# A change to a kernel

A Trainium2 kernel in Tile for eight cores. Each change is traced through the code before it is run; then its result is given, and at the end why.

## The inputs

From the reference program:

~~~python
kernel_name = 'mk_conv_seq_d2_conv_nchw128_r2_251faa'
~~~

The reference program's inputs, by name, type and shape, before any split over the cores:

~~~text
x: bfloat16 [8, 64, 64, 64]
L0_conv_k_td: bfloat16 [9, 64, 64]
L0_conv_k_dt: bfloat16 [9, 64, 64]
L0_conv_k_lr: bfloat16 [9, 64, 64]
L0_conv_k_rl: bfloat16 [9, 64, 64]
L1_conv_w_fc1: bfloat16 [16, 64]
L1_conv_ln1_w: bfloat16 [16]
L1_conv_ln1_b: bfloat16 [16]
L1_conv_w_fc2: bfloat16 [1600, 16]
L1_conv_ln2_w: bfloat16 [64]
L1_conv_ln2_b: bfloat16 [64]
L1_conv_w_expand: bfloat16 [256, 64]
L1_conv_w_shrink: bfloat16 [64, 256]
L1_conv_grn_gamma: bfloat16 [256]
L1_conv_grn_beta: bfloat16 [256]
~~~

## The kernel

This version passes the check below.

~~~python
import contextlib
from concourse import bass, mybir
from concourse.libnrt import PhysicalAddress, get_dma_mask_from_physical, logical_to_physical_core_id
from concourse.masks import make_identity
F32 = mybir.dt.float32
BF = mybir.dt.bfloat16
ALU = mybir.AluOpType
ACT = mybir.ActivationFunctionType
AX = mybir.AxisListType
CHUNKS = [(256 * j, 256) for j in range(8)]
ORDER = """
A.0.0.0 A.0.0.1 A.0.0.2 A.0.1.0 A.0.1.1 A.0.1.2 Bz.0 A.1.0.0 A.1.0.1 A.1.0.2 A.1.1.0 A.1.1.1 A.1.1.2 Bs.0 Cz.0 Cs.0 u2.0
ve.0 A.2.0.0 Bz.1 A.2.0.1 mx.0 A.2.0.2 pw.0 A.2.1.0 Bs.1 Cz.1 A.2.1.1 Cs.1 A.2.1.2 D.0 u2.1 A.3.0.0 Bz.2 ve.1 A.3.0.1
zn.0 mx.1 A.3.0.2 pw.1 A.3.1.0 A.3.1.1 Cz.2 A.3.1.2 Bz.3 Bs.2 Cs.2 u2.2 ve.2 E.0.0 E.0.1 D.1 GE.0.0 mx.2 GE.0.1 A.4.0.0
A.4.0.1 Cz.3 A.4.0.2 Bs.3 zn.1 Cs.3 A.4.1.0 Sd.0.0.2 A.4.1.1 u2.3 pw.2 Sp.0.1.3 A.4.1.2 E.1.0 ve.3 Sa.0.0.2 Sd.0.1.3
Bz.4 Bs.4 D.2 E.1.1 Cz.4 Cs.4 H.2 GE.1.0 zn.2 mx.3 Sr.0.1.3 u2.4 pw.3 E.2.0 ve.4 GE.1.1 D.3 mx.4 Sd.1.0.0 zn.3 pw.4
E.2.1 GE.2.0 Sp.2.0.5 D.4 E.3.0 H.2 GE.2.1 E.3.1 GE.3.0 GE.3.1 Sd.1.1.0 zn.4 E.4.0 GE.4.0 Sd.2.1.0 E.4.1 Sp.3.1.5 GE.4.1
Sr.2.0.5 Sd.4.0.0 Sd.3.0.2 Sr.3.1.5 Sa.3.0.2 Sa.4.1.1
"""
def input_shard_spec():
    return {"x": (("core_a", "core_b", "hbm"), None, None, None)}
def route(src_rank, arm):
    base = arm.logical - arm.logical % 8
    s = logical_to_physical_core_id(base + src_rank, arm.node_id_4, trn_type="TRN2")
    d = logical_to_physical_core_id(base, arm.node_id_4, trn_type="TRN2")
    return get_dma_mask_from_physical(s, d), PhysicalAddress.from_phys(d, node_id=arm.node_id_4)
def kernel(tc, ins, outs):
    nc = tc.nc
    ins = {k: v[tuple(slice(None) for _ in v.shape)] for k, v in ins.items()}
    out = outs[0][tuple(slice(None) for _ in range(4))]
    x = ins["x"]
    xf = x.rearrange("b c h w -> (b c) (h w)")
    with tc.sbuf_pool(name="main", bufs=1) as P, contextlib.ExitStack() as scope:
        O = P.tile([128, 2048], BF, name="O")
        every = P.tile([128, 7 * 2048], BF, name="every")
        raw = P.tile([128, 4096], BF, name="raw")
        Y = P.tile([128, 64, 36], BF, name="Y")
        Z = P.tile([128, 68, 36], BF, name="Z")
        R = P.tile([128, 32, 64], BF, name="R")
        Q = P.tile([128, 2, 34, 36], BF, name="Q")
        W = {}
        kn = ["L0_conv_k_td", "L0_conv_k_dt", "L0_conv_k_lr", "L0_conv_k_rl"]
        for n in kn:
            W[n] = P.tile([128, 5, 128], BF, name="W" + n)
        def load_w(n, e0, e1):
            k = ins[n].rearrange("t i o -> i t o")
            w = W[n][:].rearrange("p d (e o) -> p (d e) o", e=2)
            e0.dma_start(out=w[0:64, 0:9, :], in_=k)
            e1.dma_start(out=w[64:128, 1:10, :], in_=k)
        def load_x(h0, h1, e0, e1):
            e0.dma_start(out=raw[64:128, h0 * 64:h1 * 64], in_=xf[:, h0 * 64:h1 * 64])
            e1.dma_start(out=raw[0:64, h0 * 64:h1 * 64 - 1], in_=xf[:, h0 * 64 + 1:h1 * 64])
        load_w(kn[0], nc.sync, nc.sync)
        load_x(0, 8, nc.scalar, nc.scalar)
        for n in kn:
            nc.vector.memset(W[n][0:64, 4, 64:128], 0.0)
            nc.vector.memset(W[n][64:128, 0, 0:64], 0.0)
        nc.vector.memset(Y[:, :, 0:2], 0.0)
        nc.vector.memset(Y[:, :, 34:36], 0.0)
        load_x(8, 64, nc.sync, nc.scalar)
        nc.gpsimd.memset(Z[:, 2:66, 0:2], 0.0)
        nc.gpsimd.memset(Z[:, 2:66, 34:36], 0.0)
        nc.gpsimd.memset(Z[:, 0:2, :], 0.0)
        nc.gpsimd.memset(Z[:, 66:68, :], 0.0)
        nc.gpsimd.memset(Q[:, :, 0, :], 0.0)
        nc.gpsimd.memset(Q[:, :, 33, :], 0.0)
        fc1 = P.tile([16, 128], BF, name="fc1")
        fst = P.tile([125, 13, 16], BF, name="fst")
        ln1 = P.tile([16, 2], BF, name="ln1")
        ln2 = P.tile([64, 2], BF, name="ln2")
        wex = P.tile([128, 2, 64], BF, name="wex")
        wsh = P.tile([64, 256], BF, name="wsh")
        grn = P.tile([128, 2, 2], BF, name="grn")
        load_w(kn[1], nc.sync, nc.sync)
        f2 = ins["L1_conv_w_fc2"]
        nc.sync.dma_start(out=fst[:, 0:12, :], in_=f2[0:1500].rearrange("(i p) r -> p i r", p=125))
        nc.sync.dma_start(out=fst[0:100, 12, :], in_=f2[1500:1600])
        nc.sync.dma_start(out=wex[:], in_=ins["L1_conv_w_expand"].rearrange("(g p) c -> p g c", p=128))
        nc.sync.dma_start(out=wsh[:], in_=ins["L1_conv_w_shrink"])
        for p in range(2):
            nc.sync.dma_start(out=fc1[:, 64 * p:64 * p + 64], in_=ins["L1_conv_w_fc1"])
        for i, n in enumerate(["L1_conv_ln1_w", "L1_conv_ln1_b"]):
            nc.sync.dma_start(out=ln1[:, i:i + 1], in_=ins[n].rearrange("(c a) -> c a", a=1))
        for i, n in enumerate(["L1_conv_ln2_w", "L1_conv_ln2_b"]):
            nc.sync.dma_start(out=ln2[:, i:i + 1], in_=ins[n].rearrange("(c a) -> c a", a=1))
        for i, n in enumerate(["L1_conv_grn_gamma", "L1_conv_grn_beta"]):
            nc.sync.dma_start(out=grn[:, i, :], in_=ins[n].rearrange("(g c) -> c g", g=2))
        for n in kn[2:]:
            load_w(n, nc.sync, nc.sync)
        ident = P.tile([128, 128], BF, name="ident")
        m32 = P.tile([128, 32], BF, name="m32")
        c16 = P.tile([16, 16], BF, name="c16")
        rep = P.tile([16, 128], BF, name="rep")
        selq = P.tile([128, 4], BF, name="selq")
        bmask = P.tile([128, 128], BF, name="bmask")
        b0m = P.tile([128, 128], BF, name="b0m")
        b1m = P.tile([128, 128], BF, name="b1m")
        ones = P.tile([128, 128], F32, name="ones")
        mhalf = P.tile([128, 8], F32, name="mhalf")
        phalf = P.tile([128, 2], F32, name="phalf")
        f1c = P.tile([128, 128], F32, name="f1c")
        lnr = P.tile([128, 2], F32, name="lnr")
        fcr = P.tile([125, 13, 128], BF, name="fcr")
        Tp = P.tile([128, 64, 7, 7], BF, name="Tp")
        F = P.tile([128, 2, 3, 3, 128], BF, name="F")
        ln2f = P.tile([64, 1], F32, name="ln2f")
        mh = P.tile([64, 2, 128], BF, name="mh")
        weS = P.tile([64, 256], BF, name="weS")
        weT = P.tile([64, 256], BF, name="weT")
        weZ = P.tile([128, 2, 2, 256], BF, name="weZ")
        wsT = P.tile([128, 2, 128], BF, name="wsT")
        be = P.tile([128, 2], F32, name="be")
        bs = P.tile([128, 1], F32, name="bs")
        gam = P.tile([128, 2], F32, name="gam")
        wsg = P.tile([128, 2, 64], BF, name="wsg")
        mean4 = P.tile([128, 128], BF, name="mean4")
        onesb = P.tile([128, 128], BF, name="onesb")
        half = P.tile([128, 1], F32, name="half")
        warm = P.tile([128, 1], BF, name="warm")
        eps = P.tile([128, 1], F32, name="eps")
        nc.gpsimd.memset(eps[:], 1e-6)
        colsum = P.tile([128, 64], F32, name="colsum")
        psum01 = P.tile([128, 1], F32, name="psum01")
        make_identity(nc, ident[:])
        nc.gpsimd.tensor_add(m32[:], ident[:, 0:32], ident[:, 32:64])
        nc.gpsimd.tensor_add(m32[:], m32[:], ident[:, 64:96])
        nc.gpsimd.tensor_add(m32[:], m32[:], ident[:, 96:128])
        nc.gpsimd.tensor_scalar(c16[:], ident[0:16, 0:16], -1.0 / 16, 1.0 / 4096, ALU.add, ALU.mult)
        for t, v in ((selq, 0.0), (bmask, 0.0), (rep, 0.0), (ones, 1.0 / 64), (mean4, 1.0 / 256), (onesb, 1.0 / 64), (half, 0.5e-6), (mhalf, -0.5), (phalf, 0.5), (f1c, 0.0), (fcr, 0.0), (Tp, 0.0), (F, 0.0), (weZ, 0.0)):
            nc.gpsimd.memset(t[:], v)
        for k in range(4):
            s = slice(32 * k, 32 * k + 32)
            nc.gpsimd.memset(selq[s, k:k + 1], 1.0 / 64)
            nc.gpsimd.memset(bmask[s, s], 1.0)
            nc.gpsimd.tensor_copy(rep[:, 32 * k:32 * k + 16], ident[0:16, 0:16])
        for h in range(2):
            nc.gpsimd.tensor_scalar(
                mh[:, h, :].rearrange("p (k c) -> p k c", c=32),
                ident[0:64, 32 * h:32 * h + 32].rearrange("p (k c) -> p k c", k=1).to_broadcast([64, 4, 32]), -1.0 / 64, None, ALU.add)
        def prep(PP):
            for k in range(4):
                nc.gpsimd.tensor_copy(fcr[:, 0:12, 32 * k:32 * k + 16], fst[:, 0:12, :])
                nc.gpsimd.tensor_copy(fcr[0:100, 12, 32 * k:32 * k + 16], fst[0:100, 12, :])
                yield
            t1 = PP.tile([128, 512], F32, name="t1", tag="t")
            nc.tensor.matmul(t1[:, 0:16], fc1[:], c16[:], start=True, stop=True)
            for k in range(4):
                nc.scalar.copy(f1c[:, 32 * k:32 * k + 16], t1[:, 0:16])
            yield
            t1b = PP.tile([128, 512], F32, name="t1b", tag="t")
            nc.tensor.matmul(t1b[:, 0:2], rep[:], ln1[:], start=True, stop=True)
            nc.scalar.copy(lnr[:], t1b[:, 0:2])
            yield
            nc.gpsimd.tensor_scalar(b0m[:], bmask[:], lnr[:, 0:1], None, ALU.mult)
            nc.gpsimd.tensor_scalar(b1m[:], bmask[:], lnr[:, 1:2], None, ALU.mult)
            yield
            for k in range(4):
                tt = PP.tile([128, 512], F32, name="tt", tag="t")
                blocks = range(4 * k, min(4 * k + 4, 13))
                for j in blocks:
                    rows = 125 if j < 12 else 100
                    nc.tensor.matmul(tt[:, 125 * (j - 4 * k):125 * (j - 4 * k) + rows], fcr[0:rows, j, :], ident[0:rows, 0:rows], start=True, stop=True)
                    yield
                nch = 20 if k < 3 else 4
                nc.scalar.copy(Tp[:, 20 * k:20 * k + nch, 1:6, 1:6], tt[:, 0:25 * nch].rearrange("p (c a b) -> p c a b", a=5, b=5))
                yield
            for g in range(2):
                t2 = PP.tile([128, 512], F32, name="t2", tag="t")
                nc.tensor.matmul(t2[0:64, 0:128], wex[:, g, :], ident[:], start=True, stop=True)
                nc.scalar.copy(weT[:, 128 * g:128 * g + 128], t2[0:64, 0:128])
                yield
                t3 = PP.tile([128, 512], F32, name="t3", tag="t")
                nc.tensor.matmul(t3[:, 0:64], wsh[:, 128 * g:128 * g + 128], ident[0:64, 0:64], start=True, stop=True)
                nc.scalar.copy(wsT[:, g, 0:64], t3[:, 0:64])
                nc.scalar.copy(wsT[:, g, 64:128], t3[:, 0:64])
                yield
            nc.scalar.copy(ln2f[:], ln2[:, 0:1])
            nc.scalar.mul(weS[:], weT[:], ln2f[:])
            t4 = PP.tile([128, 512], F32, name="t4", tag="t")
            for g in range(2):
                nc.tensor.matmul(t4[:, g:g + 1], weT[:, 128 * g:128 * g + 128], ln2[:, 1:2], start=True, stop=True)
            nc.scalar.copy(be[:], t4[:, 0:2])
            nc.gpsimd.tensor_copy(gam[:], grn[:, 0, :])
            for g in range(2):
                nc.scalar.mul(wsg[:, g, :], wsT[:, g, 0:64], gam[:, g:g + 1])
            yield
            t5 = PP.tile([128, 512], F32, name="t5", tag="t")
            for g in range(2):
                nc.tensor.matmul(t5[:, 0:1], wsT[:, g, :], grn[:, 1, g:g + 1], start=(g == 0), stop=(g == 1))
            nc.scalar.copy(bs[:], t5[:, 0:1])
            yield
            for h in range(2):
                t6 = PP.tile([128, 512], F32, name="t6", tag="t")
                nc.tensor.matmul(t6[:, 0:256], mh[:, h, :], weS[:], start=True, stop=True)
                for k in range(4):
                    s = slice(32 * k, 32 * k + 32)
                    nc.scalar.copy(weZ[s, k & 1, h, :], t6[s, 0:256])
                    yield
            for k in range(4):
                ph, pw = k >> 1, k & 1
                s = slice(32 * k, 32 * k + 32)
                for dw in range(3):
                    for ow in range(2):
                        b = 2 * (dw - 1) + pw - ow + 2
                        if not 0 <= b <= 4:
                            continue
                        for h in range(2):
                            eng = nc.gpsimd.tensor_copy if h else nc.scalar.copy
                            for oh in range(2):
                                a = 2 * (0 - 1) + ph - oh + 2
                                eng(F[s, h, dw, :, 64 * oh + 32 * ow:64 * oh + 32 * ow + 32],
                                    Tp[s, 32 * h:32 * h + 32, a + 1:a + 6:2, b + 1].rearrange("p c d -> p d c"))
                        yield
            nc.scalar.activation(warm[:], ones[:, 0:1], ACT.Sqrt)
            yield
        hsq = P.tile([128, 1], BF, name="hsq")
        hv = P.tile([128, 1], F32, name="hv")
        L0 = P.tile([128, 128], BF, name="L0")
        L1 = P.tile([128, 128], BF, name="L1")
        epv = P.tile([128, 1], F32, name="epv")
        wc = P.tile([128, 2, 3, 3, 128], BF, name="wc")
        G = P.tile([128, 2, 64, 64], BF, name="G")
        ss = P.tile([128, 2, 10], F32, name="ss")
        nc.gpsimd.memset(ss[:], 0.0)
        with tc.psum_pool(name="pv", bufs=1) as PV:
            hp = PV.tile([128, 16], F32, name="hp", tag="v")
            wps = PV.tile([128, 512], F32, name="wps", tag="rp")
            def junk():
                nc.tensor.matmul(wps[:], W[kn[3]][:, 2, :], Z[:, 2:18, 2:34], start=True, stop=True)
            with tc.psum_pool(name="pscan", bufs=4) as PS, tc.psum_pool(name="pprep", bufs=2) as PP, tc.sbuf_pool(name="kscan", bufs=2) as KS:
                def keep(n, prev, reps=12):
                    nc.tensor.matmul(wps[:, 0:32 * reps], W[n][:, 2, :], prev[:, 2:34].rearrange("p (a m) -> p a m", a=1).to_broadcast([128, reps, 32]), start=True, stop=True)
                def step(n, prev, new, cur, rev, acc=None, split=None):
                    ps = PS.tile([128, 32], F32, name="ps")
                    order = list(range(5))
                    if rev:
                        order = order[::-1]
                    for i, d in enumerate(order):
                        nc.tensor.matmul(ps[:], W[n][:, d, :], prev[:, d:d + 32], start=(i == 0), stop=(i == 4))
                    keep(n, prev)
                    if split is not None:
                        for pw in range(2):
                            s = slice(64 * (1 - pw), 64 * (1 - pw) + 64)
                            nc.vector.scalar_tensor_tensor(out=split[pw], in0=ps[s, :], scalar=0.0, in1=cur[s, :], op0=ALU.max, op1=ALU.add)
                        return
                    kw = {} if acc is None else {"accum_out": acc}
                    nc.vector.scalar_tensor_tensor(out=new, in0=ps[:], scalar=0.0, in1=cur, op0=ALU.max, op1=ALU.add, **kw)
                def rawrow(h):
                    return raw[:, h * 64:h * 64 + 64:2]
                todo = prep(PP)
                for pw in range(2):
                    nc.vector.tensor_copy(Y[64 * (1 - pw):64 * (1 - pw) + 64, 0, 2:34], raw[64:128, pw:64:2])
                k = 0
                for h in range(1, 64):
                    step(kn[0], Y[:, h - 1, :], Y[:, h, 2:34], rawrow(h), k & 1)
                    k += 1
                    if h >= 36:
                        next(todo, None)
                def rephase(h):
                    q, m = h & 1, h >> 1
                    for pw in range(2):
                        dst = Z[64 * (1 - q):64 * (1 - q) + 64, 2 + pw:66:2, 2 + m]
                        src = Y[64 * (1 - pw):64 * (1 - pw) + 64, h, 2:34]
                        if pw == q:
                            nc.scalar.copy(dst, src)
                        else:
                            nc.gpsimd.tensor_copy(dst, src)
                rephase(63)
                for h in range(62, -1, -1):
                    direct_z = [Z[64:128, 2 + pw:66:2, 2] for pw in range(2)] if h == 0 else None
                    step(kn[1], Y[:, h + 1, :], Y[:, h, 2:34], Y[:, h, 2:34], k & 1, split=direct_z)
                    k += 1
                    if h:
                        rephase(h)
                cc = scope.enter_context(tc.collective(replica_groups=[list(range(8))], shared_outs=[every[:]], sems=len(CHUNKS)))
                for w in range(1, 64):
                    step(kn[2], Z[:, 1 + w, :], Z[:, 2 + w, 2:34], Z[:, 2 + w, 2:34], k & 1)
                    k += 1
                    next(todo, None)
                for _ in todo:
                    pass
                Rv = R[:].rearrange("p (m e) w -> p e m w", e=2)
                def column(w):
                    if w >= 2:
                        j = KS.tile([128, 32], BF, name="j")
                        nc.scalar.activation(j[:], Z[:, 2 + w, 2:34], ACT.Copy, accum_out=colsum[:, w:w + 1])
                    for b in range(2):
                        for q in range(2):
                            hf = 1 - q
                            dst = Rv[64 * b:64 * b + 64, q, :, w]
                            src = Z[64 * hf:64 * hf + 64, 2 + w, 2 + 16 * b:18 + 16 * b]
                            if b == hf:
                                nc.scalar.copy(dst, src)
                            else:
                                nc.gpsimd.tensor_copy(dst, src)
                column(63)
                for w in range(62, -1, -1):
                    step(kn[3], Z[:, 3 + w, :], Z[:, 2 + w, 2:34], Z[:, 2 + w, 2:34], k & 1, colsum[:, w:w + 1] if w < 2 else None)
                    k += 1
                    if w == 1:
                        nc.vector.tensor_reduce(out=psum01[:], in_=colsum[:, 1:64], axis=AX.X, op=ALU.add)
                    if w >= 1:
                        column(w)
                    if w % 16 == 0:
                        for kb in range(4):
                            ph, pw = kb >> 1, kb & 1
                            for h in range(2):
                                s0 = 64 * (1 - ph) + 32 * h
                                nc.sync.dma_start(out=Q[32 * kb:32 * kb + 32, h, 1 + w // 2:9 + w // 2, :], in_=Z[s0:s0 + 32, 2 + w + pw:18 + w:2, :])
            ms = scope.enter_context(contextlib.ExitStack())
            ms.enter_context(tc.manual_schedule(engines={mybir.EngineType.PE, mybir.EngineType.Activation, mybir.EngineType.DVE, mybir.EngineType.Pool}))
            for i, c in enumerate((psum01[:], colsum[:, 0:1])):
                nc.tensor.matmul(hp[:, 0:1], f1c[:], c, start=(i == 0), stop=(i == 1))
            with tc.psum_pool(name="pz", bufs=2) as PZ, tc.psum_pool(name="pe", bufs=2) as PE_, tc.sbuf_pool(name="wk", bufs=4) as K:
                vp = PZ.tile([128, 2, 256], F32, name="z")
                junk()
                nc.scalar.activation(hsq[:], hp[:, 0:1], ACT.Square)
                nc.vector.tensor_scalar(L0[:], b0m[:], hp[:, 0:1], None, ALU.mult)
                nc.tensor.matmul(vp[:, 0, 0:1], onesb[:], hsq[:], start=True, stop=True)
                junk()
                nc.scalar.activation(hv[:], vp[:, 0, 0:1], ACT.Sqrt, bias=eps[:])
                nc.scalar.activation(warm[:], be[:, 0:1], ACT.Gelu)
                nc.vector.tensor_scalar(L1[:], b1m[:], hv[:], None, ALU.mult)
                parts = [(24, 8), (16, 8), (8, 8), (4, 4), (0, 4)]
                T = [{} for _ in parts]
                def A(k, h, dw):
                    q, nw = parts[k]
                    n = 32 * nw
                    t = T[k]
                    if (h, dw) == (0, 0):
                        t["z"] = PZ.tile([128, 2, 256], F32, name="z")
                    for dh in range(3):
                        nc.tensor.matmul(t["z"][:, h, 0:n].rearrange("p (w m) -> p w m", m=32), wc[:, h, dw, dh, :],
                                         Q[:, h, q + dw:q + dw + nw, 1 + dh:33 + dh], start=(dw == 0 and dh == 0), stop=(dw == 2 and dh == 2))
                def Bz(k):
                    n = 32 * parts[k][1]
                    t = T[k]
                    t["zc"] = K.tile([128, 2, 256], BF, name="zc")
                    nc.scalar.copy(t["zc"][:, :, 0:n], t["z"][:, :, 0:n])
                def Bs(k):
                    n = 32 * parts[k][1]
                    t = T[k]
                    t["sq"] = K.tile([128, 2, 256], BF, name="sq")
                    zc = t["zc"][:, :, 0:n]
                    nc.vector.tensor_mul(t["sq"][:, :, 0:n], zc, zc)
                def stat(k, i, d):
                    v = T[k]["v"]
                    for b in range(parts[k][1] // 4):
                        for h in range(2):
                            nc.tensor.matmul(v[:, i, 4 * b:4 * b + 4], d[:, h, 128 * b:128 * b + 128], selq[:], start=(h == 0), stop=(h == 1))
                def Cz(k):
                    T[k]["v"] = PV.tile([128, 2, 8], F32, name="v", tag="v")
                    stat(k, 1, T[k]["zc"])
                def Cs(k):
                    stat(k, 0, T[k]["sq"])
                def u2(k):
                    t = T[k]
                    t["u2"] = K.tile([128, 8], F32, name="u2")
                    m = parts[k][1]
                    nc.scalar.activation(t["u2"][:, 0:m], t["v"][:, 1, 0:m], ACT.Square)
                def ve(k):
                    t = T[k]
                    t["ve"] = K.tile([128, 8], F32, name="ve")
                    m = parts[k][1]
                    nc.vector.scalar_tensor_tensor(out=t["ve"][:, 0:m], in0=t["v"][:, 0, 0:m], scalar=1.0, in1=t["u2"][:, 0:m], op0=ALU.mult, op1=ALU.subtract)
                def mx(k):
                    t = T[k]
                    m = parts[k][1]
                    nc.gpsimd.tensor_scalar(t["ve"][:, 0:m], t["ve"][:, 0:m], 0.0, epv[:], ALU.max, ALU.add)
                def pw(k):
                    t = T[k]
                    m = parts[k][1]
                    t["rs"] = K.tile([128, 8], BF, name="rs")
                    nc.gpsimd.tensor_tensor(t["rs"][:, 0:m], t["ve"][:, 0:m], mhalf[:, 0:m], ALU.pow)
                def D(k):
                    t = T[k]
                    n = 32 * parts[k][1]
                    rs = t["rs"]
                    rp = PV.tile([128, 256], F32, name="rp", tag="rp")
                    for b in range(n // 128):
                        for j in range(4):
                            nc.tensor.matmul(rp[32 * j:32 * j + 32, 128 * b:128 * b + 128], rs[:, 4 * b + j:4 * b + j + 1].to_broadcast([128, 32]), ident[:], start=True, stop=True)
                    t["rp"] = rp
                def zn(k):
                    t = T[k]
                    n = 32 * parts[k][1]
                    rp = t["rp"]
                    t["zn"] = K.tile([128, 2, 256], BF, name="zn")
                    nc.vector.tensor_mul(t["zn"][:, :, 0:n], rp[:, 0:n].rearrange("p (h f) -> p h f", h=1).to_broadcast([128, 2, n]), t["zc"][:, :, 0:n])
                def E(k, g):
                    t = T[k]
                    nw = parts[k][1]
                    n = 32 * nw
                    t[g] = PE_.tile([128, 2, 512], F32, name="e", tag="e")
                    ev = t[g][:, :, 0:2 * n].rearrange("p h (m w e) -> p h e w m", e=2, w=nw)
                    for pw in range(2):
                        for h in range(2):
                            for ph in range(2):
                                s = slice(64 * ph, 64 * ph + 64)
                                nc.tensor.matmul(ev[:, ph, pw], weZ[s, pw, h, 128 * g:128 * g + 128], t["zn"][s, h, 0:n], start=(h == 0), stop=(h == 1))
                def ws(k):
                    q, nw = parts[k]
                    return slice(2 * q, 2 * q + 2 * nw)
                def GE(k, g):
                    nw = parts[k][1]
                    gv = G[:, g, :, ws(k)].rearrange("p (m e) w -> p e m w", e=2)
                    nc.scalar.activation(gv, T[k][g][:, :, 0:64 * nw].rearrange("p e (m w) -> p e m w", w=2 * nw), ACT.Gelu, bias=be[:, g:g + 1])
                def sums(k, g, m):
                    n = 2 * parts[k][1]
                    first = {0: "d", 1: "a", 2: "d", 3: "d", 4: "a", 5: "p"}[m]
                    if m in (0, 1, 5):
                        todo = [(first, slice(0, 64), k)]
                    else:
                        todo = [(first, slice(0, 32), k), ({2: "a", 3: "p", 4: "p"}[m], slice(32, 64), 5 + k)]
                    return n, {e: (hs, ss[:, g, j:j + 1]) for e, hs, j in todo}
                def Sd(k, g, m):
                    n, w = sums(k, g, m)
                    hs, acc = w["d"]
                    gw = G[:, g, hs, ws(k)]
                    jk = K.tile([128, 64, 16], BF, name="jkd")
                    nc.vector.tensor_tensor_reduce(out=jk[:, hs, 0:n], in0=gw, in1=gw, scale=1.0, scalar=0.0, op0=ALU.mult, op1=ALU.add, accum_out=acc)
                def Sa(k, g, m):
                    n, w = sums(k, g, m)
                    hs, acc = w["a"]
                    jk = K.tile([128, 64, 16], BF, name="jka")
                    nc.scalar.activation(jk[:, hs, 0:n], G[:, g, hs, ws(k)], ACT.Square, accum_out=acc)
                def Sp(k, g, m):
                    n, w = sums(k, g, m)
                    hs, acc = w["p"]
                    c = hs.stop - hs.start
                    T[k]["p", g] = K.tile([128, 1024], BF, name="jkp")
                    gw = G[:, g, hs, ws(k)]
                    nc.gpsimd.tensor_mul(T[k]["p", g][:, 0:c * n].rearrange("p (h w) -> p h w", w=n), gw, gw)
                def Sr(k, g, m):
                    n, w = sums(k, g, m)
                    hs, acc = w["p"]
                    c = (hs.stop - hs.start) * n
                    jk = K.tile([128, 1024], BF, name="jkr")
                    nc.vector.tensor_scalar(jk[:, 0:c], T[k]["p", g][:, 0:c], 1.0, None, ALU.mult, ALU.add, accum_out=acc)
                def H(k):
                    if "h" not in T[0]:
                        T[0]["h"] = PZ.tile([128, 2, 256], F32, name="z")
                    for i in range(k):
                        nc.tensor.matmul(T[0]["h"][:, 0, :], W[kn[3]][:, 2, :], Z[:, 2:10, 2:34], start=True, stop=True)
                kc = K.tile([128, 6, 384], BF, name="kc")
                kps = [None] * 6
                def kp(i, l):
                    if l == 0:
                        if i == 0:
                            e = PE_.tile([128, 2, 512], F32, name="kp", tag="e")
                            kps[0], kps[1] = e[:, 0, 0:384], e[:, 1, 0:384]
                        elif i == 2:
                            kps[i] = PZ.tile([128, 2, 256], F32, name="z")[:].rearrange("p a b -> p (a b)")[:, 0:384]
                        elif i == 3:
                            kps[i] = PE_.tile([128, 2, 512], F32, name="kp", tag="e")[:, 0, 0:384]
                        elif i > 3:
                            kps[i] = PV.tile([128, 512], F32, name="kps", tag=("rp", "v")[i - 4])[:, 0:384]
                    nc.tensor.matmul(kps[i], (L0, L1)[l][:], F[:, i // 3, i % 3].rearrange("p a b -> p (a b)"), start=(l == 0), stop=(l == 1))
                def mask(i, eng, src):
                    eng.tensor_mul(wc[:, i // 3, i % 3].rearrange("p a (k c) -> p (a k) c", c=32),
                                   src.rearrange("p (k c) -> p k c", c=32),
                                   m32[:].rearrange("p (k c) -> p k c", k=1).to_broadcast([128, 12, 32]))
                def direct(i):
                    mask(i, nc.vector, kps[i])
                def staged(i, eng):
                    nc.scalar.copy(kc[:, i, :], kps[i])
                    mask(i, eng, kc[:, i, :])
                for i, l in ((0, 0), (1, 0), (4, 0), (0, 1), (1, 1), (4, 1), (2, 0), (2, 1), (5, 0), (5, 1), (3, 0), (3, 1)):
                    kp(i, l)
                nc.vector.tensor_scalar(epv[:], hv[:], hv[:], 1e-6, ALU.mult, ALU.mult)
                direct(0)
                direct(1)
                staged(4, nc.gpsimd)
                staged(2, nc.vector)
                direct(3)
                staged(5, nc.vector)
                column(0)
                run = {f.__name__: f for f in (A, Bz, Bs, Cz, Cs, u2, ve, mx, pw, D, zn, E, GE, Sd, Sa, Sp, Sr, H)}
                for step_ in ORDER.split():
                    f, *args = step_.split(".")
                    run[f](*map(int, args))
                s2 = P.tile([128, 2], F32, name="s2")
                gx = P.tile([128, 2], BF, name="gx")
                rn = P.tile([128, 1], F32, name="rn")
                wg = P.tile([128, 2, 64], F32, name="wg")
                wf = P.tile([128, 2, 64], BF, name="wf")
                mp = PV.tile([128, 1], F32, name="mp", tag="v")
                nc.tensor.matmul(mp[:], ones[:], half[:], start=True, stop=False)
                H(20)
                nc.vector.tensor_reduce(out=s2[:], in_=ss[:], axis=AX.X, op=ALU.add)
                nc.gpsimd.tensor_tensor(gx[:], s2[:], phalf[:, 0:2], ALU.pow)
                def grn_tail():
                    for g in range(2):
                        nc.tensor.matmul(mp[:], mean4[:], gx[:, g:g + 1], start=False, stop=(g == 1))
                    nc.vector.tensor_mul(wg[:], wsg[:], gx[:].rearrange("p (g a) -> p g a", a=1).to_broadcast([128, 2, 64]))
                    nc.vector.reciprocal(rn[:], mp[:])
                    nc.vector.scalar_tensor_tensor(out=wf[:], in0=wg[:], scalar=rn[:], in1=wsT[:, :, 0:64], op0=ALU.mult, op1=ALU.add)
        Gf = G[:].rearrange("p g h w -> p g (h w)")
        Rf = R[:].rearrange("p h w -> p (h w)")
        subs = [(0, 128), (128, 128)] + [(256 * j, 256) for j in range(1, 8)]
        with tc.psum_pool(name="po", bufs=6) as PO:
            o = {}
            def resid(i):
                s0, n = subs[i]
                o[i] = PO.tile([128, 512], F32, name="o")
                nc.tensor.matmul(o[i][:, 0:n], ident[:], Rf[:, s0:s0 + n], start=True, stop=False)
            grn_tail()
            for i in range(6):
                resid(i)
            for i, (s0, n) in enumerate(subs):
                if i >= 6:
                    resid(i)
                for g in range(2):
                    for b in range(2):
                        f0 = 2048 * b + s0
                        nc.tensor.matmul(o[i][64 * b:64 * b + 64, 0:n], wf[:, g, :], Gf[:, g, f0:f0 + n], start=False, stop=(g == 1))
                if i % 2:
                    nc.scalar.activation(O[:, s0:s0 + n], o[i][:, 0:n], ACT.Identity, bias=bs[:])
                else:
                    nc.vector.tensor_scalar(O[:, s0:s0 + n], o[i][:, 0:n], bs[:], None, ALU.add)
        ms.close()
        ms.enter_context(tc.manual_schedule(engines={mybir.EngineType.SP, mybir.EngineType.Activation, mybir.EngineType.Pool}))
        of = out.rearrange("r c h w -> r c (h w)")
        for arm in tc.SwitchCoreId([mybir.EngineType.Pool, mybir.EngineType.SP]):
            rank = arm.logical % 8
            if rank:
                mask, pa = route(rank, arm)
                for j, (s0, n) in enumerate(CHUNKS):
                    e0 = 7 * s0 + (rank - 1) * n
                    cc.remote_dma(every[:, e0:e0 + n], O[:, s0:s0 + n], remote_sem=cc.sems[j], pid=pa.pnc, routing_id=pa.rid, dma_engine_mask=mask)
            else:
                cc.wait_entry_barrier(synchronizes=[])
                inc = sum(bin(route(r, arm)[0]).count("1") for r in range(1, 8))
                for j, (s0, n) in enumerate(CHUNKS):
                    cc.wait_inc(cc.sems[j], inc, acquire=[every[:, 7 * s0:7 * (s0 + n)]])
                ob = of.rearrange("r c (b f) -> r b c f", b=2)
                def others(j):
                    s0, n = CHUNKS[j]
                    for b in range(2):
                        nc.sync.dma_start(
                            out=ob[1:8, b, :, s0:s0 + n].rearrange("r c f -> c r f"),
                            in_=every[64 * b:64 * b + 64, 7 * s0:7 * (s0 + n)].rearrange("p (r f) -> p r f", r=7))
                for f0, f1 in ((0, 512), (512, 1280), (1280, 2048)):
                    nc.sync.dma_start(out=ob[0, :, :, f0:f1], in_=O[:, f0:f1])
                for j in range(8):
                    others(j)
~~~

## The check

Each version is built for the chip and then run in the instruction-level simulator with its race detector on. The run must end, and the outputs must be finite and agree with the reference within bounds. A version can fail by a data race, a semaphore race, a deadlock, NaN or inf, wrong values, a read of memory that it has not written, or a refusal by the build. The simulator fills memory that was never written with NaN and refuses most reads of bytes that still belong to an earlier tile. Tile gives a tile its slot at its first write; tiles of one tag take their slots in the order in which the code first writes them, while other ready work may be reordered; a deadlock over slots is found when the kernel is built. The race detector takes semaphore waits and drains, with what follows from them, as order. Queue order serves between TensorE's matmuls and transposes, except in the row-tile case below; on another engine it does not order a compute instruction's write after an earlier compute instruction's read, whatever the distance. It also counts as data races, when nothing orders them, two engines on one PSUM bank and 32-partition quadrant, reads included; two matmuls from different row tiles of one tiling mode into one bank and quadrant; and two Pool instructions in which different Q7 cores both read or both write the same 16 partitions, the cores being counted from each operand's start partition. A wait on an engine's compute instruction covers its earlier compute instructions. Most reads of SBUF or PSUM bytes last written under another tensor's name are refused, padding included.

## Change 1, to the kernel above

~~~diff
--- before.py
+++ after.py
@@ -498,17 +498,17 @@
         Gf = G[:].rearrange("p g h w -> p g (h w)")
         Rf = R[:].rearrange("p h w -> p (h w)")
         subs = [(0, 128), (128, 128)] + [(256 * j, 256) for j in range(1, 8)]
-        with tc.psum_pool(name="po", bufs=6) as PO:
+        with tc.psum_pool(name="po", bufs=4) as PO:
             o = {}
             def resid(i):
                 s0, n = subs[i]
                 o[i] = PO.tile([128, 512], F32, name="o")
                 nc.tensor.matmul(o[i][:, 0:n], ident[:], Rf[:, s0:s0 + n], start=True, stop=False)
+            for i in range(4):
+                resid(i)
             grn_tail()
-            for i in range(6):
-                resid(i)
             for i, (s0, n) in enumerate(subs):
-                if i >= 6:
+                if i >= 4:
                     resid(i)
                 for g in range(2):
                     for b in range(2):
~~~

### Trace

1. The diff's parts.
 - `PO` goes from `bufs=6` to `bufs=4`. Each `o` tile is [128, 512] F32, 2048 bytes per partition, so one bank each.
 - `resid(0)` to `resid(3)` now come before `grn_tail()`. Before the change, `resid(0)` to `resid(5)` came after it.
 - The in-loop guard becomes `i >= 4`, so sub-blocks 4 to 8 get their residual inside the loop.

2. Coverage of the sub-blocks. `subs` has 2 + 7 = 9 entries. Indices 0 to 3 are seeded ahead and 4 to 8 in the loop, so each `o[i]` gets one `start=True` matmul before its `wf` matmuls. The widths are 128 or 256 columns, inside 512. The numbers are complete.

3. Do four slots stall the loop for ever?
 - At i=4, `resid(4)` needs the slot of `o[0]`. Its last reader is the DVE `tensor_scalar` of i=0, which needs only the i=0 matmuls, already issued.
 - At i=5 the slot of `o[1]` is freed by the ACT `activation` of i=1. At i=8 the slot of `o[4]` is freed by the DVE write of i=4.
 - Each wait points to work earlier in PE order, so the rotation within `o` is sound.

4. Are the operands of the hoisted matmuls ready? `ident` is set at the start. `Rf` views `R`, whose final column is written by `column(0)` before the ORDER run. That needs nothing from the tail, so no unwritten read arises.

5. Accumulation bits. `mp` is opened by `nc.tensor.matmul(mp[:], ones[:], half[:], start=True, stop=False)` and continued by `grn_tail` with `start=False`. Between them now stand four `start=True` matmuls. The Trainium skill's PSUM page says such a matmul clears bits over its whole bank and written quadrants, so the question is whether an `o` tile can take the bank of `mp`.

6. Which banks?
 - `pv` is the outermost PSUM pool, with tags `v` and `rp`, one bank each. Inside it `pscan` and `pprep` take 4 + 2, and later `pz` takes 2 and `pe` takes 2 × 2. Each phase fills all 8 banks.
 - The line `Gf = ...` stands outside the `with` of `pv`, so `pv`, `pz` and `pe` have all been left when `po` opens.
 - Under nested pool allocation, `po` starts where `pv` started. With `pv` on banks 0 and 1, `po` covers 0 to 3, including `mp`'s bank under tag `v`. Cutting six to four does not take that first bank out.

7. When is `mp` given up? A release depends on all of a tile's accessors. `mp` is written by the two `mean4` matmuls and read by `nc.vector.reciprocal(rn[:], mp[:])`, all in `grn_tail`, traced after `po` opens. So `mp` is live until that reciprocal, and an overlapping `o` tile must wait for it. This keeps the silent clearing of step 5 from happening, at the price of a wait.

8. Trace PE under `tc.manual_schedule`, which includes PE and DVE; `ms.close()` comes only after the `po` block.
 - Old order: `mean4` g=0, g=1, then `resid(0)`. A wait on `mp`'s release is met once DVE does `wg` and `rn`.
 - New order: `resid(0)`, `resid(1)`, `resid(2)`, `resid(3)`, then `mean4` g=0, g=1. If any of the four takes `mp`'s bank, it waits for `reciprocal`, which waits for the `mean4` g=1 matmul, queued on PE behind that `resid`. Manual order forbids moving it ahead, so the cycle closes.

9. Could placement avoid it? Eight banks less `pv`'s two leave six, so four tiles would fit if `po` were placed beside a still-live `pv`. The printed lines do not show the allocator's choice. This is the one way the version is sound; values would then be unchanged, since `mp` and the `o` tiles would be in separate banks.

10. Remaining places. `wf` still precedes every `wf` matmul through its DVE write. The output copies, `O`, and the remote sends are untouched. Engines on one `o` bank are ordered by the tile dependencies, so no bank conflict is added.

11. Weighing. Sub-block cover, slot rotation and operands hold. The serious fault is the wait cycle between an early `resid` and the release of `mp`, given that `po` reuses the banks of the closed `pv`. It would be met at build as a slot deadlock. The forecast is a deadlock, with a pass remaining possible if `po` is placed clear of `mp`.

Verdict before the run: it deadlocks (chance of passing: 44 in 100).

### Result

The version deadlocked.

~~~text
concourse.bass_interp.DeadlockException: Deadlock detected!
Core 0, ins I-3425, BassTilePoolBoundary (release boundary of pool pv) from kernel.py::225 deadlocked waiting for instruction I-3440, InstReciprocal from kernel.py::496 to complete in instruction I-3425
Core 0, ins I-3425, BassTilePoolBoundary (release boundary of pool pv) from kernel.py::225 deadlocked waiting for instruction I-3437, InstMatmult from kernel.py::494 to complete in instruction I-3425
Core 0, ins I-3425, BassTilePoolBoundary (release boundary of pool pv) from kernel.py::225 deadlocked waiting for instruction I-3438, InstMatmult from kernel.py::494 to complete in instruction I-3425
Core 0, ins I-3426, BassTilePoolBoundary (alloc boundary of pool po) from kernel.py::501 deadlocked waiting for instruction I-3425, BassTilePoolBoundary (release boundary of pool pv) from kernel.py::225 to complete in instruction I-3426
Core 0, ins I-3430, InstMatmult from kernel.py::506 deadlocked waiting for instruction I-3426, BassTilePoolBoundary (alloc boundary of pool po) from kernel.py::501 to complete in instruction I-3430
Core 0, ins I-3432, InstMatmult from kernel.py::506 deadlocked waiting for instruction I-3426, BassTilePoolBoundary (alloc boundary of pool po) from kernel.py::501 to complete in instruction I-3432
Core 0, ins I-3432, InstMatmult from kernel.py::506 deadlocked waiting for instruction I-3430, InstMatmult from kernel.py::506 to start in instruction I-3432
Core 0, ins I-3434, InstMatmult from kernel.py::506 deadlo
~~~

## Trying a fix

Step 8 found this cycle. The hoisted resid, I-3430 (line 506), waits for po's boundary I-3426, which waits for pv's release I-3425. That release needs mean4 matmuls I-3437 and I-3438 (line 494) and reciprocal I-3440 (line 496), behind resid on PE. Nesting po inside pv removes that wait.

~~~diff
--- before.py
+++ after.py
@@ -496,27 +496,27 @@
                     nc.vector.reciprocal(rn[:], mp[:])
                     nc.vector.scalar_tensor_tensor(out=wf[:], in0=wg[:], scalar=rn[:], in1=wsT[:, :, 0:64], op0=ALU.mult, op1=ALU.add)
-        Gf = G[:].rearrange("p g h w -> p g (h w)")
-        Rf = R[:].rearrange("p h w -> p (h w)")
-        subs = [(0, 128), (128, 128)] + [(256 * j, 256) for j in range(1, 8)]
-        with tc.psum_pool(name="po", bufs=4) as PO:
-            o = {}
-            def resid(i):
-                s0, n = subs[i]
-                o[i] = PO.tile([128, 512], F32, name="o")
-                nc.tensor.matmul(o[i][:, 0:n], ident[:], Rf[:, s0:s0 + n], start=True, stop=False)
-            for i in range(4):
-                resid(i)
-            grn_tail()
-            for i, (s0, n) in enumerate(subs):
-                if i >= 4:
+            Gf = G[:].rearrange("p g h w -> p g (h w)")
+            Rf = R[:].rearrange("p h w -> p (h w)")
+            subs = [(0, 128), (128, 128)] + [(256 * j, 256) for j in range(1, 8)]
+            with tc.psum_pool(name="po", bufs=4) as PO:
+                o = {}
+                def resid(i):
+                    s0, n = subs[i]
+                    o[i] = PO.tile([128, 512], F32, name="o")
+                    nc.tensor.matmul(o[i][:, 0:n], ident[:], Rf[:, s0:s0 + n], start=True, stop=False)
+                for i in range(4):
                     resid(i)
-                for g in range(2):
-                    for b in range(2):
-                        f0 = 2048 * b + s0
-                        nc.tensor.matmul(o[i][64 * b:64 * b + 64, 0:n], wf[:, g, :], Gf[:, g, f0:f0 + n], start=False, stop=(g == 1))
-                if i % 2:
-                    nc.scalar.activation(O[:, s0:s0 + n], o[i][:, 0:n], ACT.Identity, bias=bs[:])
-                else:
-                    nc.vector.tensor_scalar(O[:, s0:s0 + n], o[i][:, 0:n], bs[:], None, ALU.add)
+                grn_tail()
+                for i, (s0, n) in enumerate(subs):
+                    if i >= 4:
+                        resid(i)
+                    for g in range(2):
+                        for b in range(2):
+                            f0 = 2048 * b + s0
+                            nc.tensor.matmul(o[i][64 * b:64 * b + 64, 0:n], wf[:, g, :], Gf[:, g, f0:f0 + n], start=False, stop=(g == 1))
+                    if i % 2:
+                        nc.scalar.activation(O[:, s0:s0 + n], o[i][:, 0:n], ACT.Identity, bias=bs[:])
+                    else:
+                        nc.vector.tensor_scalar(O[:, s0:s0 + n], o[i][:, 0:n], bs[:], None, ALU.add)
         ms.close()
         ms.enter_context(tc.manual_schedule(engines={mybir.EngineType.SP, mybir.EngineType.Activation, mybir.EngineType.Pool}))
~~~

With pv still open, po gets four banks beside its two, six of eight. It reuses only banks of pz and pe, whose last accessors, H(20) on PE and the GE activations included, precede the residuals and do not depend on grn_tail. mp keeps its own bank, so its accumulation survives. The slot rotation points backwards. The remaining risk is a wait at the pool boundaries that the printed lines do not show, which seems small. Chance of passing: 91 in 100.

The patched version passed the check.

The run confirms that the patched version builds and passes; it was not run on a chip. The patch cures the fault and gives up no part of the change, while `pv`'s two banks stay held through the output loop. The run does not show which banks `po` took. In the try, "behind resid on PE" fits only the two `mean4` matmuls: the reciprocal is a DVE instruction, held through them.

## Why change 1 failed

The message shows that `po`, opened after `pv` has closed, waits by its alloc boundary for the release of `pv`, and so for the last users of its tiles. The `resid` matmuls wait for that boundary, whichever bank their `o` tile gets. Before the change `grn_tail()` came first, so `pv`'s PE users stood ahead of the first `resid` in the manual order, and the DVE `reciprocal` needed nothing on PE behind them.

On a chip. The build stops while the instructions are being ordered, so no program exists and nothing reaches a chip.

The trace in hindsight. The forecast was right. Steps 7 and 8 decided it: `mp` lives until `reciprocal`, and manual PE order holds `mean4` behind the `resid` matmuls.

Step 8 is too narrow in "If any of the four takes `mp`'s bank": the cycle is real, but the wait is for the release of the whole pool `pv`, whichever bank each tile gets.

Step 9 left a pass open through a "still-live `pv`". In the failing version the `with` of `pv` is already left there, and the message shows `po` waiting for its release, so that doubt is settled. The patched version keeps `pv` open and passes with four slots, as the step's count of six free banks allows. Step 11 is false in "slot deadlock": the printed waits turn on the pool boundaries, and none is on a tile's slot. The bank counts of step 6 (2 + 4 + 2 and 2 + 2 + 4) recount to 8.

To carry over. When matmuls into a newly opened PSUM pool are moved ahead of the last uses of a tile from a pool closed just before, under a manual engine order, check whether the new pool waits for the old one's release and whether those last uses are queued behind the moved matmuls.
